# A change to a kernel

A Trainium2 kernel in raw Bass. Each change is traced through the code before it is run; then its result is given, and at the end why.

## The inputs

From the reference program:

~~~python
kernel_name = 'mk_conv_preact_d1_conv_nchw128_846b3b'
_drawn_inputs = setup_inputs
def setup_inputs(seed: int = 0):
    np.random.seed(seed)
    _w = jnp.asarray
    def _rec_inputs():
        import jax
        import jax.numpy as jnp
        _gk = jax.random.key(seed)
        x = -0.0001142 + 0.9999 * jax.random.normal(jax.random.fold_in(_gk, 1), (64, 128, 36, 100), jnp.float32)
        return x
    x = _rec_inputs()
    def _L0_conv_setup():
        import jax, jax.numpy as jnp
        import numpy as np
        B, C, H, W = (64, 128, 36, 100)
        KSZ = 9
        PAD = 4
        key = jax.random.key(seed)
        k1, k2 = jax.random.split(key, 2)
        x = jax.random.normal(k1, (B, C, H, W), dtype=jnp.float32)
        kernel = jax.random.normal(k2, (C, KSZ, 1, C), dtype=jnp.float32) * 0.02
        bias = jnp.zeros((C,), dtype=jnp.float32)
        return {'x': x, 'kernel': kernel, 'bias': bias}
    _L0_conv_all = _L0_conv_setup()
    _L0_conv_in = {k: v for k, v in _L0_conv_all.items() if k in ('kernel', 'bias', )}
    del _L0_conv_all
    return {
        "x": x,
        "L0_conv_kernel": _L0_conv_in["kernel"],
        "L0_conv_bias": _L0_conv_in["bias"],
    }
def setup_inputs(seed=0):
    import zlib
    import numpy as np
    out = dict(_drawn_inputs(seed))
    spreads = {'L0_conv_bias': (0.0, 0.1)}
    factors = {}
    for name, (base, spread) in spreads.items():
        noise = np.random.default_rng([zlib.crc32(name.encode()), seed]).standard_normal(out[name].shape)
        drawn = base * np.exp(spread * noise) if base else spread * noise
        out[name] = jnp.asarray(drawn.astype(out[name].dtype))
    for name, factor in factors.items():
        out[name] = (out[name] * factor).astype(out[name].dtype)
    return out
~~~

## The kernel

This version passes the check below.

~~~python
import concourse.bass as bass
from concourse import mybir
from contextlib import ExitStack
def conv_scan_kernel(nc: bass.Bass, x: bass.AP, taps: bass.AP, bias: bass.AP, out: bass.AP):
    f32 = mybir.dt.float32
    ALU = mybir.AluOpType
    ACT = mybir.ActivationFunctionType
    IMAGES, C, H, W = x.shape
    TAPS = taps.shape[1]
    PAD = TAPS // 2
    NORM_GROUP = 4
    EPS = 1e-5
    CHAINS = (0, 1)
    G = 8
    GROUPS = IMAGES // (len(CHAINS) * G)
    ROWS = GROUPS * H
    M = 3
    BLOCKS = TAPS // M
    STREAMS = 2 * M - 1
    U = W // M + 1
    K = U
    S = G * K
    PLANE = S + 2
    R = 3
    CHUNKS = H // R
    ALL_CHUNKS = GROUPS * CHUNKS
    XS, NS = 3, 2
    HALF = H // 2 * W
    PIECES = 4
    PIECE = HALF // PIECES
    SLOTS, FIRST_SLOTS = 4, 7
    BN = 2 * PIECES * 6
    AGGREGATE, MEANS, VARIANCES, SCALES = 29, 30, 31, 32
    LANES = (0, 1)
    LEAD = 2
    STEPS = ROWS + LEAD
    MIDDLE = G // 2
    HALVES = ((0, MIDDLE), (MIDDLE, G))
    def work(lane, step):
        if step < LEAD:
            return (0, step) + HALVES[lane]
        if step < ROWS:
            return (lane, step - LEAD * lane, 0, G)
        return (1, step - LEAD) + HALVES[lane]
    def step_of(c, n):
        return n + LEAD * c
    def sources(lane, step):
        c, n, lo, hi = work(lane, step)
        if n % H == 0:
            return []
        return [(s, max(lo, a), min(hi, b)) for s in LANES for sc, sn, a, b in [work(s, step - 1)]
                if sc == c and max(lo, a) < min(hi, b)]
    def readers(lane, step):
        return [r for r in LANES if step + 1 < STEPS and lane in [s for s, _, _ in sources(r, step + 1)]]
    def before_next_group(c, step):
        g, r = divmod(step - LEAD * c, H)
        return (g, r) if g + 1 < GROUPS else None
    readings = {step: [] for step in range(STEPS)}
    def read_from(c, g, first):
        step = first
        for j in range(2 * G):
            for squares in (False, True):
                while len(readings[step]) == (3 if step < H and step % R == 1 else 2):
                    step += 1
                readings[step].append((c, g, j, squares))
    read_from(0, 1, LEAD + 1)
    read_from(1, 1, LEAD + 1)
    for g in range(2, GROUPS):
        read_from(1, g, H * (g - 1) - 4)
        read_from(0, g, H * (g - 1) + AGGREGATE - 2 * G)
    def norm_part(c, k, at):
        if c == 0 and k == 1:
            return (0, G) if at == R - 1 else (0, 0)
        return ((0, 3), (3, 6), (6, 8))[at]
    x_view = x.rearrange("b c h w -> c b (h w)")
    out_view = out.rearrange("b c h w -> c b (h w)")
    def first_image(c, g):
        return (c * GROUPS + g) * G
    ctx = ExitStack()
    with ctx:
        def sb(name, shape, dt=f32):
            return ctx.enter_context(nc.sbuf_tensor(name, shape, dt))
        def sem(name):
            return ctx.enter_context(nc.semaphore(name))
        def per_chain(make, name):
            return [make(f"{name}{c}") for c in CHAINS]
        def per_lane(make, name):
            return [make(f"{name}{lane}") for lane in LANES]
        xr = per_chain(lambda n: sb(n, [C, XS, G, R * W]), "xr")
        xn = per_chain(lambda n: sb(n, [C, NS, R, M, S]), "xn")
        positive = per_lane(lambda n: sb(n, [C, G, W]), "positive")
        z = per_lane(lambda n: sb(n, [C, 7 * PLANE]), "z")
        e = per_lane(lambda n: sb(n, [C, M, S]), "e")
        middle = per_lane(lambda n: sb(n, [C, 2, S]), "middle")
        ends = per_lane(lambda n: sb(n, [C, 2, S]), "ends")
        plus_one = per_lane(lambda n: sb(n, [C, G, U]), "plus_one")
        part = per_lane(lambda n: sb(n, [C, 2, G, U]), "part")
        w = sb("w", [C, STREAMS, BLOCKS, C])
        bias_col = sb("bias_col", [C, 1])
        stat_in = sb("stat_in", [C, SLOTS, HALF])
        bn = sb("bn", [C, G, BN])
        mean_var = per_chain(lambda n: sb(n, [C, G, 2]), "mean_var")
        minus_base = per_chain(lambda n: sb(n, [C, G]), "minus_base")
        sums = per_chain(lambda n: sb(n, [C, 2, 2, G]), "sums")
        sum_work = per_chain(lambda n: sb(n, [C, 5, G]), "sum_work")
        unused = sb("unused", [C, 2, HALF], mybir.dt.bfloat16)
        stat = per_chain(lambda n: sb(n, [C, 6, G]), "stat")
        norm = per_chain(lambda n: sb(n, [C, 2, 2, G]), "norm")
        group_mean = sb("group_mean", [C, C])
        warm = sb("warm", [C, 1])
        def bank(name):
            return ctx.enter_context(nc.psum_tensor(name, [C, 512], f32))
        one_ps = bank("one_ps")
        minus_ps = bank("minus_ps")
        y_ps = per_lane(lambda n: ctx.enter_context(nc.psum_tensor(n, [C, M, 512], f32)), "y_ps")
        mean_ps, variance_ps = one_ps[:, 0:G], one_ps[:, G:2 * G]
        spare = xr[1][:, XS - 1, :, :].rearrange("p g n -> p (g n)")
        w_raw = spare[:, 0:TAPS * C].rearrange("p (t j o) -> p j t o", t=BLOCKS, j=M)
        w_work = spare[:, TAPS * C:TAPS * C + 2 * BLOCKS * C].rearrange("p (i t o) -> p i t o", i=2, t=BLOCKS)
        weights_loaded = sem("weights_loaded")
        x_loaded = [[sem(f"x_loaded{c}_{s}") for s in range(XS)] for c in CHAINS]
        x_stored = [[sem(f"x_stored{c}_{s}") for s in range(XS)] for c in CHAINS]
        stat_loaded = [sem(f"stat_loaded{s}") for s in range(FIRST_SLOTS)]
        stat_taken = [sem(f"stat_taken{s}") for s in range(FIRST_SLOTS)]
        sum_taken = sem("sum_taken")
        mask_cleared = sem("mask_cleared")
        mask_ready = sem("mask_ready")
        pads_cleared = sem("pads_cleared")
        rows_cleared = sem("rows_cleared")
        rows_copied = sem("rows_copied")
        weights_step = sem("weights_step")
        planes_written = sem("planes_written")
        one_done = per_lane(sem, "one_done")
        one_taken = per_lane(sem, "one_taken")
        minus_done = per_lane(sem, "minus_done")
        ends_done = per_lane(sem, "ends_done")
        part_ready = per_lane(sem, "part_ready")
        y02_ready = per_lane(sem, "y02_ready")
        y1_ready = per_lane(sem, "y1_ready")
        q_ready = per_lane(sem, "q_ready")
        e_ready = per_lane(sem, "e_ready")
        f_ready = per_lane(sem, "f_ready")
        middle_ready = per_lane(sem, "middle_ready")
        e2_ready = per_lane(sem, "e2_ready")
        ends_ready = per_lane(sem, "ends_ready")
        plane0_read = per_lane(sem, "plane0_read")
        positive_ready = per_lane(sem, "positive_ready")
        row_final = per_lane(sem, "row_final")
        norm_ready = per_chain(sem, "norm_ready")
        first_normalised = sem("first_normalised")
        first_norm_ready = sem("first_norm_ready")
        base_taken = per_chain(sem, "base_taken")
        sums_step = per_chain(sem, "sums_step")
        stats_step = per_chain(sem, "stats_step")
        mean_in = per_chain(sem, "mean_in")
        mean_out = per_chain(sem, "mean_out")
        var_in = per_chain(sem, "var_in")
        var_out = per_chain(sem, "var_out")
        var_eps = per_chain(sem, "var_eps")
        root_ready = per_chain(sem, "root_ready")
        warmed = sem("warmed")
        block = ctx.enter_context(nc.Block())
        def x_row(c, n, lo, hi):
            k, r = divmod(n, R)
            return xr[c][:, k % XS, lo:hi, r * W:(r + 1) * W]
        def xn_row(c, n, lo, hi):
            k, r = divmod(n, R)
            return xn[c][:, k % NS, r, :, K * lo:K * hi]
        D = (PLANE, 2 * PLANE, 1, PLANE + 1, 2 * PLANE + 1)
        F2, F1 = 3 * PLANE, 4 * PLANE
        def plane(lane, at, lo, hi):
            return z[lane][:, at + K * lo:at + K * hi]
        def planes(lane, first, second, lo, hi):
            apart, at = second - first, first + K * lo
            return z[lane][:, at:at + 2 * apart].rearrange("p (i n) -> p i n", n=apart)[:, :, 0:K * (hi - lo)]
        def planes3(lane, lo, hi):
            return z[lane][:, 1:1 + M * PLANE].rearrange("p (m n) -> p m n", n=PLANE)[:, :, K * lo:K * hi]
        def by_image(a):
            return a.rearrange("p (g k) -> p g k", k=K)
        def image_planes(c, k, b):
            rows = xr[c][:, k % XS, b, :].rearrange("p (r w) -> p r w", w=W)
            at = K * b
            return ((rows[:, :, 0:W:M], xn[c][:, k % NS, :, 0, at:at + U]),
                    (rows[:, :, 1:W].rearrange("p r (k m) -> p r m k", m=M)[:, :, 0:2, :],
                     xn[c][:, k % NS, :, 1:M, at:at + U - 1]))
        FIRST_NORM = ((0, 2), (4, 6))
        FIRST_NORM_1 = (0, 4)
        half_slot, half_use, half_behind = {}, {}, {}
        CHUNK_OF_SLOT = {SLOTS: (0, 2), SLOTS + 1: (1, 1), SLOTS + 2: (1, 2)}
        WEIGHTS_SLOT = FIRST_SLOTS - 1
        uses, latest = [0] * FIRST_SLOTS, [None] * FIRST_SLOTS
        def half_in(slot):
            if slot < SLOTS:
                return stat_in[:, slot, :]
            c, k = CHUNK_OF_SLOT[slot]
            return xr[c][:, k, :, :].rearrange("p g n -> p (g n)")[:, 0:HALF]
        def place_half(c, g, j, slot):
            half_slot[c, g, j] = slot
            half_use[c, g, j] = uses[slot]
            half_behind[c, g, j] = latest[slot]
            uses[slot] += 1
            latest[slot] = (c, g, j)
        FIRST_ORDER = list(range(2 * G - 4)) + [2 * G - 4, 2 * G - 2, 2 * G - 3, 2 * G - 1]
        FREE_ORDER = (6, 4, 5, 0, 1, 2, 3)
        for i, j in enumerate(FIRST_ORDER):
            place_half(0, 0, j, i % WEIGHTS_SLOT)
        for i, j in enumerate(FIRST_ORDER):
            place_half(1, 0, j, FREE_ORDER[i % FIRST_SLOTS])
        last_first = list(latest)
        for c in CHAINS:
            for g in range(1, GROUPS):
                for j in range(2 * G):
                    place_half(c, g, j, 2 * c + j % 2)
        COPIED = (2, 1)
        def copies_by(c, b):
            return G * c + b + 1
        def loads_of(c, k):
            return len(range(k % XS, k + 1, XS)) - (k % XS < COPIED[c])
        def summed(c, g):
            return range(G) if g else range(0, G, 2)
        def summed_before(c, g):
            return sum(len(summed(c, i)) for i in range(g))
        STAT_STEPS = 8
        SUM_STEPS = 3
        WEIGHT_STEPS = 6
        WEIGHTS_BEHIND = 9
        @block.sync
        def _(sp):
            def slot_free(slot, behind):
                if behind:
                    c, g, j = behind
                    sp.wait_ge(stat_taken[slot], half_use[behind] + 1)
                    if g == 0 and j % 2 == 0:
                        sp.wait_ge(rows_copied, copies_by(c, j // 2))
                elif slot == WEIGHTS_SLOT:
                    sp.wait_ge(weights_step, WEIGHT_STEPS)
            def load_half(c, g, j):
                slot = half_slot[c, g, j]
                b, half = divmod(j, 2)
                slot_free(slot, half_behind[c, g, j])
                sp.dma_start(
                    half_in(slot),
                    x_view[:, first_image(c, g) + b, half * HALF:(half + 1) * HALF],
                ).then_inc(stat_loaded[slot], 16)
            def load(c, k):
                g, part = divmod(k, CHUNKS)
                if k >= XS:
                    sp.wait_ge(x_stored[c][k % XS], 16 * (k // XS))
                sp.dma_start(
                    xr[c][:, k % XS, :, :],
                    x_view[:, first_image(c, g):first_image(c, g) + G, part * R * W:(part + 1) * R * W],
                ).then_inc(x_loaded[c][k % XS], 16)
            def store(c, k):
                g, part = divmod(k, CHUNKS)
                last = {}
                for n in range(R * k, R * (k + 1)):
                    for lane in LANES:
                        if work(lane, step_of(c, n))[0] == c:
                            last[lane] = step_of(c, n)
                for lane in last:
                    sp.wait_ge(row_final[lane], last[lane] + 1)
                sp.dma_start(
                    out_view[:, first_image(c, g):first_image(c, g) + G, part * R * W:(part + 1) * R * W],
                    xr[c][:, k % XS, :, :],
                ).then_inc(x_stored[c][k % XS], 16)
            for j in FIRST_ORDER[:WEIGHTS_BEHIND]:
                load_half(0, 0, j)
            sp.dma_start(spare[:, 0:TAPS * C], taps.rearrange("c k one o -> c (k one o)")).then_inc(weights_loaded, 16)
            sp.dma_start(bias_col[:, :], bias.rearrange("(c one) -> c one", one=1)).then_inc(weights_loaded, 16)
            for j in FIRST_ORDER[WEIGHTS_BEHIND:]:
                load_half(0, 0, j)
            for j in FIRST_ORDER:
                load_half(1, 0, j)
            for slot in range(SLOTS, FIRST_SLOTS):
                c, k = CHUNK_OF_SLOT[slot]
                slot_free(slot, last_first[slot])
                load(c, k)
            for c in CHAINS:
                for j in range(2):
                    load_half(c, 1, j)
            for step in range(STEPS):
                for c, g, j, squares in readings[step]:
                    if squares and j + 2 < 2 * G:
                        load_half(c, g, j + 2)
                for c in CHAINS:
                    at = before_next_group(c, step)
                    if at and at[1] == AGGREGATE and at[0] + 2 < GROUPS:
                        for j in range(2):
                            load_half(c, at[0] + 2, j)
                for c in CHAINS:
                    k, part = divmod(step - LEAD * c, R)
                    if part == 0 and 0 < k <= ALL_CHUNKS:
                        store(c, k - 1)
                    if part == R - 2 and 0 < k <= ALL_CHUNKS - XS:
                        load(c, k - 1 + XS)
            g, part = divmod(ALL_CHUNKS - 1, CHUNKS)
            for r in range(R):
                step = step_of(1, R * (ALL_CHUNKS - 1) + r)
                for lane in LANES:
                    if work(lane, step)[0] == 1:
                        sp.wait_ge(row_final[lane], step + 1)
                first = (part * R + r) * W
                sp.dma_start(
                    out_view[:, first_image(1, g):first_image(1, g) + G, first:first + W],
                    x_row(1, R * (ALL_CHUNKS - 1) + r, 0, G),
                ).then_inc(x_stored[1][(ALL_CHUNKS - 1) % XS], 16)
            for c in CHAINS:
                for s in range(XS):
                    count = len(range(s, ALL_CHUNKS, XS))
                    if c == 1 and s == (ALL_CHUNKS - 1) % XS:
                        count += R - 1
                    sp.wait_ge(x_stored[c][s], 16 * count)
        @block.gpsimd
        def _(pool):
            nc.gpsimd.memset(group_mean[:, :], 1.0 / NORM_GROUP).then_inc(mask_cleared, 1)
            blocks = group_mean[:, :].rearrange("p (a b) -> p a b", b=NORM_GROUP)
            pool.wait_ge(mask_cleared, 1)
            nc.gpsimd.affine_select(out=blocks, in_=blocks, compare_op=ALU.is_ge, fill=0.0, base=0,
                                    pattern=[[-NORM_GROUP, C // NORM_GROUP], [0, NORM_GROUP]],
                                    channel_multiplier=1).then_inc(mask_cleared, 1)
            pool.wait_ge(mask_cleared, 2)
            nc.gpsimd.affine_select(out=blocks, in_=blocks, compare_op=ALU.is_ge, fill=0.0,
                                    base=NORM_GROUP - 1,
                                    pattern=[[NORM_GROUP, C // NORM_GROUP], [0, NORM_GROUP]],
                                    channel_multiplier=-1).then_inc(mask_ready, 1)
            def clear_rows(c):
                nc.gpsimd.memset(xn[c][:, :, :, :, :], 0.0).then_inc(rows_cleared, 1)
            def copy_rows(c, b):
                slot, count = half_slot[c, 0, 2 * b], COPIED[c]
                pool.wait_ge(stat_loaded[slot], 16 * (half_use[c, 0, 2 * b] + 1))
                nc.gpsimd.tensor_copy(
                    xr[c][:, 0:count, b, :],
                    half_in(slot)[:, 0:count * R * W].rearrange("p (k n) -> p k n", k=count),
                ).then_inc(rows_copied, 1)
            def final(lane, step):
                c, n, lo, hi = work(lane, step)
                pool.wait_ge(positive_ready[lane], step + 1)
                if step + 1 < STEPS:
                    pool.wait_ge(ends_ready[1] if lane else middle_ready[1], step + 2)
                nc.gpsimd.tensor_tensor(x_row(c, n, lo, hi), positive[lane][:, lo:hi, :], x_row(c, n, lo, hi),
                                        ALU.add).then_inc(row_final[lane], 1)
            clear_rows(0)
            for b in range(G):
                copy_rows(0, b)
            clear_rows(1)
            for b in range(5):
                copy_rows(1, b)
            final(0, 0)
            for b in range(5, G):
                copy_rows(1, b)
            final(1, 0)
            for step in range(1, STEPS):
                for lane in LANES:
                    final(lane, step)
        @block.tensor
        def _(pe):
            def products(bank, weight, moving, start=False, stop=False):
                return nc.tensor.matmul(bank, weight, moving, start=start, stop=stop,
                                        skip_group_check=True)
            def blocks_of(bank, i, stream, images, first, end, onto=False):
                for t in (1, 0, 2):
                    lo, hi = max(first, 1 - t), min(end, U + 1 - t)
                    last = products(by_image(bank[:, 0:S])[:, images, lo - first:hi - first], w[:, i, t, :],
                                    by_image(stream)[:, images, lo + t - 1:hi + t - 1],
                                    not onto and t == 1, t == BLOCKS - 1)
                return last
            def middle_products(lane, step):
                _, _, lo, hi = work(lane, step)
                other, other_step = 1 - lane, step if lane else step - 1
                pe.wait_ge(e_ready[lane], step + 1)
                if step:
                    pe.wait_ge(plane0_read[lane], step)
                blocks_of(y_ps[lane][:, 0, :], 3, e[lane][:, 1, :], slice(lo, hi), 0, U)
                pe.wait_ge(middle_ready[lane], step + 1)
                if other_step >= 0:
                    pe.wait_ge(one_taken[other], other_step + 1)
                blocks_of(one_ps, 1, middle[lane][:, 0, :], slice(lo, hi), 0, U).then_inc(one_done[lane], 1)
                if other_step >= 0:
                    pe.wait_ge(part_ready[other], 2 * other_step + 2)
                blocks_of(minus_ps, 2, middle[lane][:, 1, :], slice(lo, hi), 0, U).then_inc(minus_done[lane], 1)
            def end_products(lane, step):
                _, _, lo, hi = work(lane, step)
                pe.wait_ge(y02_ready[lane], step + 1)
                pe.wait_ge(ends_ready[lane], step + 1)
                blocks_of(y_ps[lane][:, 2, :], 0, ends[lane][:, 0, :], slice(lo, hi), 1, U, onto=True)
                blocks_of(y_ps[lane][:, 1, :], 4, ends[lane][:, 1, :], slice(lo, hi), 0, U - 1,
                          onto=True).then_inc(ends_done[lane], 1)
            def average_means(c, g):
                pe.wait_ge(mean_in[c], g + 1)
                nc.tensor.matmul(mean_ps, group_mean[:, :], mean_var[c][:, :, 0],
                                 start=True, stop=True).then_inc(mean_out[c], 1)
            def average_variances(c, g):
                pe.wait_ge(var_in[c], g + 1)
                nc.tensor.matmul(variance_ps, group_mean[:, :], stat[c][:, 1, :],
                                 start=True, stop=True).then_inc(var_out[c], 1)
            def averages(step):
                for c in CHAINS:
                    at = before_next_group(c, step)
                    if at and at[1] in (MEANS, VARIANCES):
                        pe.wait_ge(one_taken[1], step + 1)
                        if at[1] == MEANS:
                            average_means(c, at[0] + 1)
                        else:
                            average_variances(c, at[0] + 1)
            def averages_read(step):
                for c in CHAINS:
                    at = before_next_group(c, step)
                    if at and at[1] == MEANS:
                        pe.wait_ge(var_in[c], at[0] + 2)
                    if at and at[1] == VARIANCES:
                        pe.wait_ge(var_eps[c], at[0] + 2)
            def stay_warm(count):
                for _ in range(count):
                    products(one_ps[:, 0:512], w[:, 0, 0, :], w[:, 0:2, 0:2, :], start=True, stop=True)
            pe.wait_ge(pads_cleared, 1)
            for lane in LANES:
                for j in range(1, M):
                    last = products(y_ps[lane][:, j, :], z[lane][:, 0:C], z[lane][:, 0:512], start=True, stop=True)
            last.then_inc(planes_written, 1)
            pe.wait_ge(mask_ready, 1)
            pe.wait_ge(weights_step, WEIGHT_STEPS)
            average_means(0, 0)
            average_variances(0, 0)
            pe.wait_ge(var_eps[0], 1)
            stay_warm(3)
            def first_averages_1():
                pe.wait_ge(one_taken[1], LEAD)
                average_means(1, 0)
                average_variances(1, 0)
                pe.wait_ge(var_eps[1], 1)
            for step in range(STEPS):
                if step == LEAD:
                    first_averages_1()
                middle_products(0, step)
                middle_products(1, step)
                averages(step)
                for lane in LANES:
                    end_products(lane, step)
                averages_read(step)
        @block.scalar
        def _(act):
            def normalise(c, k, first, end):
                g = k // CHUNKS
                if first == 0 and (c or k):
                    if loads_of(c, k):
                        act.wait_ge(x_loaded[c][k % XS], 16 * loads_of(c, k))
                    else:
                        act.wait_ge(rows_copied, copies_by(c, G - 1))
                    act.wait_ge(stats_step[c], STAT_STEPS * (g + 1))
                    if k >= NS:
                        for lane in LANES:
                            act.wait_ge(q_ready[lane], step_of(c, R * (k - NS + 1) - 1) + 1)
                for b in range(first, end):
                    for rows, rows_n in image_planes(c, k, b):
                        last = nc.scalar.activation(rows_n, rows, ACT.Identity,
                                                    scale=norm[c][:, g % 2, 0, b:b + 1],
                                                    bias=norm[c][:, g % 2, 1, b:b + 1])
                if end == G:
                    last.then_inc(norm_ready[c], 1)
                return last
            def take_one(lane, step):
                _, _, lo, hi = work(lane, step)
                act.wait_ge(one_done[lane], step + 1)
                if step:
                    act.wait_ge(part_ready[lane], 2 * step)
                nc.scalar.activation(plus_one[lane][:, lo:hi, :], by_image(one_ps[:, 0:S])[:, lo:hi, 0:U],
                                     ACT.Identity, bias=bias_col[:, 0:1]).then_inc(one_taken[lane], 1)
            def positive_part(lane, step):
                _, _, lo, hi = work(lane, step)
                for reader in readers(lane, step):
                    act.wait_ge(q_ready[reader], step + 2)
                if not readers(lane, step):
                    act.wait_ge(ends_done[lane], step + 1)
                    act.wait_ge(y1_ready[lane], step + 1)
                if step:
                    act.wait_ge(row_final[lane], step)
                nc.scalar.activation(positive[lane][:, lo:hi, 0:W:M],
                                     by_image(y_ps[lane][:, 0, 0:S])[:, lo:hi, 0:U],
                                     ACT.Relu).then_inc(plane0_read[lane], 1)
                nc.scalar.activation(
                    positive[lane][:, lo:hi, 1:W].rearrange("p g (k m) -> p m g k", m=M)[:, 0:2, :, :],
                    y_ps[lane][:, 1:M, 0:S].rearrange("p m (g k) -> p m g k", k=K)[:, :, lo:hi, 0:U - 1],
                    ACT.Relu).then_inc(positive_ready[lane], 1)
            taken = []
            def take_sum(c, g, j):
                b, half = divmod(j, 2)
                slot, use = half_slot[c, g, j], half_use[c, g, j]
                if g and j == 0:
                    act.wait_ge(mean_in[c], g)
                act.wait_ge(stat_loaded[slot], 16 * (use + 1))
                if half == 0:
                    nc.scalar.activation(minus_base[c][:, b:b + 1], half_in(slot)[:, 0:1], ACT.Copy,
                                         scale=-1.0).then_inc(base_taken[c], 1)
                    act.wait_ge(base_taken[c], summed_before(c, g) + summed(c, g).index(b) + 1)
                if taken:
                    act.wait_ge(sum_taken, len(taken))
                nc.scalar.activation(unused[:, 0, :], half_in(slot), ACT.Identity,
                                     bias=minus_base[c][:, b:b + 1],
                                     accum_out=sums[c][:, 0, half, b:b + 1]).then_inc(sum_taken, 1)
            def take_square_sum(c, g, j):
                b, half = divmod(j, 2)
                slot, use = half_slot[c, g, j], half_use[c, g, j]
                if taken:
                    act.wait_ge(stat_taken[taken[-1][0]], taken[-1][1] + 1)
                nc.scalar.activation(unused[:, 1, :], half_in(slot), ACT.Square,
                                     bias=minus_base[c][:, b:b + 1],
                                     accum_out=sums[c][:, 1, half, b:b + 1]).then_inc(stat_taken[slot], 1)
                taken.append((slot, use))
            def roots(c, g):
                act.wait_ge(var_eps[c], g + 1)
                nc.scalar.activation(stat[c][:, 3, :], stat[c][:, 2, :], ACT.Sqrt).then_inc(root_ready[c], 1)
            def read(c, g, j, squares):
                if squares:
                    take_square_sum(c, g, j)
                else:
                    take_sum(c, g, j)
            def normalised_in(step):
                early, mid, late = [], [], []
                for c in CHAINS:
                    k, at = divmod(step - LEAD * c, R)
                    if not 0 <= k < ALL_CHUNKS - 1:
                        continue
                    first, end = norm_part(c, k + 1, at)
                    if step >= ROWS:
                        mid.append((c, k + 1, first, end))
                    elif c == 0:
                        early.append((c, k + 1, first, min(first + 1, end)))
                        mid.append((c, k + 1, first + 1, end))
                    else:
                        split = first + (at == R - 1)
                        mid.append((c, k + 1, first, split))
                        late.append((c, k + 1, split, end))
                return [[part for part in parts if part[2] < part[3]] for parts in (early, mid, late)]
            def take_half(c, j):
                take_sum(c, 0, j)
                take_square_sum(c, 0, j)
            act.wait_ge(warmed, 1)
            nc.scalar.activation(warm[:, 0:1], warm[:, 0:1], ACT.Sqrt)
            halves_1 = [2 * b + half for b in summed(1, 0) for half in range(2)]
            for b in summed(0, 0):
                for half in range(2):
                    take_half(0, 2 * b + half)
            take_sum(1, 0, halves_1[0])
            roots(0, 0)
            take_square_sum(1, 0, halves_1[0])
            act.wait_ge(rows_cleared, 1)
            act.wait_ge(rows_copied, copies_by(0, G - 1))
            act.wait_ge(stats_step[0], STAT_STEPS)
            for first, end in FIRST_NORM:
                normalise(0, 0, first, end).then_inc(first_norm_ready, 1)
            take_sum(1, 0, halves_1[1])
            act.wait_ge(weights_loaded, 32)
            take_one(0, 0)
            take_square_sum(1, 0, halves_1[1])
            take_one(1, 0)
            take_half(1, halves_1[2])
            positive_part(0, 0)
            take_sum(1, 0, halves_1[3])
            positive_part(1, 0)
            take_square_sum(1, 0, halves_1[3])
            take_one(0, 1)
            take_sum(1, 0, halves_1[4])
            take_one(1, 1)
            take_square_sum(1, 0, halves_1[4])
            for j in halves_1[5:]:
                take_half(1, j)
            positive_part(0, 1)
            positive_part(1, 1)
            roots(1, 0)
            act.wait_ge(rows_cleared, len(CHAINS))
            normalise(1, 0, *FIRST_NORM_1).then_inc(first_norm_ready, 1)
            for step in range(LEAD, STEPS):
                early, mid, late = normalised_in(step)
                take_one(0, step)
                for c in CHAINS:
                    at = before_next_group(c, step)
                    if at and at[1] == SCALES:
                        roots(c, at[0] + 1)
                for reading in readings[step][:1]:
                    read(*reading)
                for part in early:
                    normalise(*part)
                take_one(1, step)
                for reading in readings[step][1:2]:
                    read(*reading)
                for part in mid:
                    normalise(*part)
                positive_part(0, step)
                for part in late:
                    normalise(*part)
                for reading in readings[step][2:]:
                    read(*reading)
                positive_part(1, step)
        @block.vector
        def _(dve):
            def clear(a):
                return nc.vector.memset(a, 0.0)
            clear(warm[:, :]).then_inc(warmed, 1)
            for lane in LANES:
                clear(z[lane][:, :])
                last = clear(y_ps[lane][:, 0, :])
            last.then_inc(pads_cleared, 1)
            def take_pieces(c, j, first=0, end=PIECES):
                b, half = divmod(j, 2)
                slot, use = half_slot[c, 0, j], half_use[c, 0, j]
                if first == 0:
                    dve.wait_ge(stat_loaded[slot], 16 * (use + 1))
                for at in range(first, end):
                    i = 6 * (half * PIECES + at)
                    last = nc.vector.bn_stats(bn[:, b, i:i + 6],
                                              half_in(slot)[:, at * PIECE:(at + 1) * PIECE])
                if end == PIECES:
                    last.then_inc(stat_taken[slot], 1)
            def channel_stats(c, g, end=True):
                images, count = summed(c, g), H * W
                of = slice(images.start, images.stop, images.step)
                base = SUM_STEPS * g
                total, mean, square = sum_work[c][:, 0:2, of], sum_work[c][:, 2, of], sum_work[c][:, 3, of]
                last = 2 * images[-1] + 1
                dve.wait_ge(stat_taken[half_slot[c, g, last]], half_use[c, g, last] + 1)
                nc.vector.tensor_tensor(total, sums[c][:, :, 0, of], sums[c][:, :, 1, of],
                                        ALU.add).then_inc(sums_step[c], 1)
                dve.wait_ge(sums_step[c], base + 1)
                nc.vector.tensor_scalar(mean, total[:, 0, :], 1.0 / count, None, ALU.mult).then_inc(sums_step[c], 1)
                dve.wait_ge(sums_step[c], base + 2)
                nc.vector.tensor_tensor(square, mean, mean, ALU.mult).then_inc(sums_step[c], 1)
                nc.vector.tensor_tensor(mean_var[c][:, of, 0], mean, minus_base[c][:, of], ALU.subtract)
                dve.wait_ge(sums_step[c], base + 3)
                last = nc.vector.scalar_tensor_tensor(mean_var[c][:, of, 1], total[:, 1, :], 1.0 / count, square,
                                                      ALU.mult, ALU.subtract)
                if end:
                    last.then_inc(mean_in[c], 1)
            def group_variance(c, g):
                base = STAT_STEPS * g
                dve.wait_ge(mean_out[c], g + 1)
                nc.vector.tensor_tensor(stat[c][:, 4, :], mean_var[c][:, :, 0], mean_ps,
                                        ALU.subtract).then_inc(stats_step[c], 1)
                nc.vector.tensor_scalar(stat[c][:, 0, :], mean_ps, -1.0, None, ALU.mult)
                dve.wait_ge(stats_step[c], base + 1)
                nc.vector.tensor_tensor(stat[c][:, 5, :], stat[c][:, 4, :], stat[c][:, 4, :],
                                        ALU.mult).then_inc(stats_step[c], 1)
                dve.wait_ge(stats_step[c], base + 2)
                nc.vector.tensor_tensor(stat[c][:, 1, :], stat[c][:, 5, :], mean_var[c][:, :, 1],
                                        ALU.add).then_inc(var_in[c], 1)
            def variance_eps(c, g):
                dve.wait_ge(var_out[c], g + 1)
                nc.vector.tensor_scalar(stat[c][:, 2, :], variance_ps, EPS, None,
                                        ALU.add).then_inc(var_eps[c], 1)
            def scale_and_shift(c, g):
                base = STAT_STEPS * g
                scale, shift = norm[c][:, g % 2, 0, :], norm[c][:, g % 2, 1, :]
                dve.wait_ge(root_ready[c], g + 1)
                nc.vector.reciprocal(stat[c][:, 4, :], stat[c][:, 3, :]).then_inc(stats_step[c], 1)
                dve.wait_ge(stats_step[c], base + 3)
                nc.vector.tensor_tensor(stat[c][:, 5, :], stat[c][:, 4, :], stat[c][:, 4, :],
                                        ALU.mult).then_inc(stats_step[c], 1)
                dve.wait_ge(stats_step[c], base + 4)
                nc.vector.tensor_tensor(stat[c][:, 3, :], stat[c][:, 5, :], stat[c][:, 2, :],
                                        ALU.mult).then_inc(stats_step[c], 1)
                dve.wait_ge(stats_step[c], base + 5)
                nc.vector.tensor_scalar(stat[c][:, 5, :], stat[c][:, 3, :], -0.5, 1.5, ALU.mult,
                                        ALU.add).then_inc(stats_step[c], 1)
                dve.wait_ge(stats_step[c], base + 6)
                nc.vector.tensor_tensor(scale, stat[c][:, 4, :], stat[c][:, 5, :],
                                        ALU.mult).then_inc(stats_step[c], 1)
                dve.wait_ge(stats_step[c], base + 7)
                nc.vector.tensor_tensor(shift, stat[c][:, 0, :], scale, ALU.mult).then_inc(stats_step[c], 1)
            def outer_outputs(lane, step):
                _, _, lo, hi = work(lane, step)
                one, minus = plus_one[lane][:, lo:hi, :], by_image(minus_ps[:, 0:S])[:, lo:hi, 0:U]
                t1, t2 = part[lane][:, 0, lo:hi, :], part[lane][:, 1, lo:hi, :]
                two, y_1, y_2 = (by_image(y_ps[lane][:, j, 0:S])[:, lo:hi, :] for j in range(M))
                dve.wait_ge(one_taken[lane], step + 1)
                dve.wait_ge(minus_done[lane], step + 1)
                if step:
                    dve.wait_ge(y1_ready[lane], step)
                nc.vector.tensor_tensor(t1, one, minus, ALU.add).then_inc(part_ready[lane], 1)
                nc.vector.tensor_tensor(t2, one, minus, ALU.subtract).then_inc(part_ready[lane], 1)
                dve.wait_ge(part_ready[lane], 2 * step + 1)
                if step:
                    dve.wait_ge(positive_ready[lane], step)
                nc.vector.scalar_tensor_tensor(y_1[:, :, 0:U - 1], two[:, :, 0:U - 1], 4.0, t1[:, :, 0:U - 1],
                                               ALU.mult, ALU.add)
                nc.vector.tensor_tensor(y_2[:, :, 0:U - 1], t1[:, :, 1:U], two[:, :, 1:U],
                                        ALU.add).then_inc(y02_ready[lane], 1)
            def inner_outputs(lane, step):
                _, _, lo, hi = work(lane, step)
                two = by_image(y_ps[lane][:, 0, 0:S])[:, lo:hi, 0:U]
                dve.wait_ge(part_ready[lane], 2 * step + 2)
                dve.wait_ge(y02_ready[lane], step + 1)
                nc.vector.scalar_tensor_tensor(two, two, 2.0, part[lane][:, 1, lo:hi, :], ALU.mult,
                                               ALU.add).then_inc(y1_ready[lane], 1)
            def input_row(lane, step):
                c, n, lo, hi = work(lane, step)
                if n >= R:
                    dve.wait_ge(norm_ready[c], n // R)
                if step:
                    dve.wait_ge(ends_ready[lane], step)
                if n % H == 0:
                    last = nc.vector.tensor_copy(planes3(lane, lo, hi), xn_row(c, n, lo, hi))
                for source, a, b in sources(lane, step):
                    dve.wait_ge(ends_done[source], step)
                    dve.wait_ge(y1_ready[source], step)
                    last = nc.vector.scalar_tensor_tensor(planes3(lane, a, b), y_ps[source][:, :, K * a:K * b], 0.0,
                                                          xn_row(c, n, a, b), ALU.max, ALU.add)
                last.then_inc(q_ready[lane], 1)
            def first_streams(lane, step):
                _, _, lo, hi = work(lane, step)
                at = slice(K * lo, K * hi)
                shape = [C, 2, K * (hi - lo)]
                dve.wait_ge(q_ready[lane], step + 1)
                nc.vector.tensor_tensor(e[lane][:, 0:2, at], planes(lane, D[0], D[1], lo, hi),
                                        planes(lane, D[2], D[3], lo, hi), ALU.subtract).then_inc(e_ready[lane], 1)
                nc.vector.tensor_tensor(planes(lane, F2, F1, lo, hi),
                                        plane(lane, D[2], lo, hi)[:, None, :].to_broadcast(shape),
                                        planes(lane, D[3], D[1], lo, hi), ALU.subtract).then_inc(f_ready[lane], 1)
            def last_streams(lane, step):
                _, _, lo, hi = work(lane, step)
                at = slice(K * lo, K * hi)
                shape = [C, 2, K * (hi - lo)]
                dve.wait_ge(f_ready[lane], step + 1)
                nc.vector.scalar_tensor_tensor(middle[lane][:, :, at], planes(lane, D[1], F1, lo, hi), 2.0,
                                               plane(lane, F2, lo, hi)[:, None, :].to_broadcast(shape),
                                               ALU.mult, ALU.add).then_inc(middle_ready[lane], 1)
            def last_difference(lane, step):
                _, _, lo, hi = work(lane, step)
                nc.vector.tensor_tensor(e[lane][:, 2, K * lo:K * hi], plane(lane, D[2], lo, hi),
                                        plane(lane, D[4], lo, hi), ALU.subtract).then_inc(e2_ready[lane], 1)
            def end_streams(lane, step):
                _, _, lo, hi = work(lane, step)
                at = slice(K * lo, K * hi)
                dve.wait_ge(e2_ready[lane], step + 1)
                nc.vector.scalar_tensor_tensor(ends[lane][:, :, at], e[lane][:, 0:2, at], 2.0, e[lane][:, 1:3, at],
                                               ALU.mult, ALU.subtract).then_inc(ends_ready[lane], 1)
            def small_statistics(c, step):
                at = before_next_group(c, step)
                if at and at[1] == AGGREGATE:
                    channel_stats(c, at[0] + 1)
                if at and at[1] == MEANS:
                    group_variance(c, at[0] + 1)
                if at and at[1] == VARIANCES:
                    variance_eps(c, at[0] + 1)
                if at and at[1] == SCALES:
                    scale_and_shift(c, at[0] + 1)
            def make_weights():
                a0, a1, a2 = (w_raw[:, j, :, :] for j in range(M))
                outer, mixed = w_work[:, 0, :, :], w_work[:, 1, :, :]
                dve.wait_ge(weights_loaded, 32)
                nc.vector.tensor_tensor(outer, a0, a2, ALU.add).then_inc(weights_step, 1)
                nc.vector.scalar_tensor_tensor(mixed, a2, 4.0, a0, ALU.mult, ALU.add).then_inc(weights_step, 1)
                nc.vector.tensor_scalar(w[:, 0, :, :], a0, 0.5, None, ALU.mult)
                nc.vector.tensor_copy(w[:, 4, :, :], a2)
                dve.wait_ge(weights_step, 2)
                nc.vector.tensor_tensor(w[:, 1, :, :], outer, a1, ALU.add).then_inc(weights_step, 1)
                nc.vector.tensor_tensor(w[:, 2, :, :], outer, a1, ALU.subtract).then_inc(weights_step, 1)
                nc.vector.scalar_tensor_tensor(w[:, 3, :, :], a1, 2.0, mixed, ALU.mult,
                                               ALU.add).then_inc(weights_step, 1)
                dve.wait_ge(weights_step, 5)
                nc.vector.tensor_scalar(w[:, 1, :, :], w[:, 1, :, :], 0.5, None, ALU.mult)
                nc.vector.tensor_scalar(w[:, 2, :, :], w[:, 2, :, :], 1.0 / 6.0, None, ALU.mult)
                nc.vector.tensor_scalar(w[:, 3, :, :], w[:, 3, :, :], -1.0 / 6.0, None,
                                        ALU.mult).then_inc(weights_step, 1)
            def put_together(c, images):
                dve.drain()
                for image in images:
                    last = nc.vector.bn_aggr(mean_var[c][:, image, :], bn[:, image, :])
                return last
            def normalise_first(c, images):
                for b in images:
                    for rows, rows_n in image_planes(c, 0, b):
                        last = nc.vector.tensor_scalar(rows_n, rows, norm[c][:, 0, 0, b:b + 1],
                                                       norm[c][:, 0, 1, b:b + 1], ALU.mult, ALU.add)
                last.then_inc(first_normalised, 1)
            def row_begins(lane, step):
                input_row(lane, step)
                first_streams(lane, step)
                last_streams(lane, step)
            def row_ends(step):
                outer_outputs(0, step)
                inner_outputs(0, step)
                last_difference(0, step)
                last_difference(1, step)
                end_streams(0, step)
                end_streams(1, step)
                outer_outputs(1, step)
                inner_outputs(1, step)
                for c in CHAINS:
                    small_statistics(c, step)
            pieced = [[b for b in range(G) if b not in summed(c, 0)] for c in CHAINS]
            for b in pieced[0]:
                take_pieces(0, 2 * b)
                if b == pieced[0][-1]:
                    put_together(0, pieced[0][:-1])
                take_pieces(0, 2 * b + 1)
                if b == pieced[0][1]:
                    make_weights()
            channel_stats(0, 0, end=False)
            put_together(0, pieced[0][-1:]).then_inc(mean_in[0], 1)
            halves_1 = [2 * b + half for b in pieced[1] for half in range(2)]
            group_variance(0, 0)
            variance_eps(0, 0)
            take_pieces(1, halves_1[0], 0, 1)
            scale_and_shift(0, 0)
            dve.wait_ge(rows_cleared, 1)
            dve.wait_ge(rows_copied, copies_by(0, G - 1))
            dve.wait_ge(stats_step[0], STAT_STEPS)
            for lane in LANES:
                normalise_first(0, range(FIRST_NORM[lane][1], HALVES[lane][1]))
            dve.wait_ge(planes_written, 1)
            for lane in LANES:
                dve.wait_ge(first_normalised, lane + 1)
                dve.wait_ge(first_norm_ready, lane + 1)
                row_begins(lane, 0)
            take_pieces(1, halves_1[0], 1, PIECES)
            row_ends(0)
            for lane in LANES:
                row_begins(lane, 1)
            take_pieces(1, halves_1[1])
            take_pieces(1, halves_1[2])
            row_ends(1)
            for j in halves_1[3:7]:
                take_pieces(1, j)
            put_together(1, pieced[1][:-1])
            take_pieces(1, halves_1[7])
            channel_stats(1, 0, end=False)
            put_together(1, pieced[1][-1:]).then_inc(mean_in[1], 1)
            input_row(0, LEAD)
            group_variance(1, 0)
            first_streams(0, LEAD)
            variance_eps(1, 0)
            last_streams(0, LEAD)
            scale_and_shift(1, 0)
            dve.wait_ge(rows_cleared, len(CHAINS))
            dve.wait_ge(rows_copied, copies_by(1, G - 1))
            dve.wait_ge(stats_step[1], STAT_STEPS)
            normalise_first(1, range(FIRST_NORM_1[1], G))
            dve.wait_ge(first_normalised, len(LANES) + 1)
            dve.wait_ge(first_norm_ready, len(LANES) + 1)
            row_begins(1, LEAD)
            for step in range(LEAD, STEPS):
                row_ends(step)
                if step + 1 < STEPS:
                    for lane in LANES:
                        row_begins(lane, step + 1)
def kernel(x, L0_conv_kernel, L0_conv_bias):
    import numpy as np
    import concourse.bacc as bacc
    from concourse import mybir
    from concourse.bass_utils import run_bass_kernel_spmd
    nc = bacc.Bacc("TRN2", target_bir_lowering=False, num_devices=1)
    arrays, args = {}, []
    for name, a in (("x", x), ("taps", L0_conv_kernel), ("bias", L0_conv_bias)):
        a = np.ascontiguousarray(a)
        arrays[f"in_{name}"] = a
        args.append(nc.dram_tensor(f"in_{name}", a.shape, mybir.dt.from_np(a.dtype), kind="ExternalInput").ap())
    out = nc.dram_tensor("out", arrays["in_x"].shape, mybir.dt.float32, kind="ExternalOutput").ap()
    conv_scan_kernel(nc, *args, out)
    r = run_bass_kernel_spmd(nc, [arrays], core_ids=[0])
    return r.results[0]["out"]
~~~

## The check

Each version is built for the chip and then run in the instruction-level simulator with its race detector on. The run must end, and the outputs must be finite and agree with the reference within bounds. A version can fail by a data race, a semaphore race, a deadlock, NaN or inf, wrong values, a read of memory that it has not written, or a refusal by the build. The simulator fills memory that was never written with NaN and refuses most reads of bytes that still belong to an earlier tile.

## Change 1, to the kernel above

~~~diff
--- before.py
+++ after.py
@@ -32,7 +32,7 @@
     BN = 2 * PIECES * 6
     AGGREGATE, MEANS, VARIANCES, SCALES = 29, 30, 31, 32
     LANES = (0, 1)
-    LEAD = 2
+    LEAD = 3
     STEPS = ROWS + LEAD
     MIDDLE = G // 2
     HALVES = ((0, MIDDLE), (MIDDLE, G))
@@ -68,9 +68,7 @@
     for g in range(2, GROUPS):
         read_from(1, g, H * (g - 1) - 4)
         read_from(0, g, H * (g - 1) + AGGREGATE - 2 * G)
-    def norm_part(c, k, at):
-        if c == 0 and k == 1:
-            return (0, G) if at == R - 1 else (0, 0)
+    def norm_part(at):
         return ((0, 3), (3, 6), (6, 8))[at]
     x_view = x.rearrange("b c h w -> c b (h w)")
     out_view = out.rearrange("b c h w -> c b (h w)")
@@ -148,6 +146,7 @@
         row_final = per_lane(sem, "row_final")
         norm_ready = per_chain(sem, "norm_ready")
         first_normalised = sem("first_normalised")
+        second_normalised = sem("second_normalised")
         first_norm_ready = sem("first_norm_ready")
         base_taken = per_chain(sem, "base_taken")
         sums_step = per_chain(sem, "sums_step")
@@ -339,16 +338,29 @@
                     pool.wait_ge(ends_ready[1] if lane else middle_ready[1], step + 2)
                 nc.gpsimd.tensor_tensor(x_row(c, n, lo, hi), positive[lane][:, lo:hi, :], x_row(c, n, lo, hi),
                                         ALU.add).then_inc(row_final[lane], 1)
+            def normalise_second(b):
+                for rows, rows_n in image_planes(0, 1, b):
+                    last = nc.gpsimd.tensor_scalar(rows_n, rows, norm[0][:, 0, 0, b:b + 1],
+                                                   norm[0][:, 0, 1, b:b + 1], ALU.mult, ALU.add)
+                last.then_inc(second_normalised, 1)
             clear_rows(0)
             for b in range(G):
                 copy_rows(0, b)
             clear_rows(1)
-            for b in range(5):
-                copy_rows(1, b)
+            copy_rows(1, 0)
+            copy_rows(1, 1)
+            pool.wait_ge(stats_step[0], STAT_STEPS)
+            for b in range(G):
+                normalise_second(b)
+                if b == MIDDLE:
+                    copy_rows(1, 2)
+            copy_rows(1, 3)
+            copy_rows(1, 4)
             final(0, 0)
-            for b in range(5, G):
-                copy_rows(1, b)
+            copy_rows(1, 5)
             final(1, 0)
+            copy_rows(1, 6)
+            copy_rows(1, 7)
             for step in range(1, STEPS):
                 for lane in LANES:
                     final(lane, step)
@@ -520,7 +532,7 @@
                     k, at = divmod(step - LEAD * c, R)
                     if not 0 <= k < ALL_CHUNKS - 1:
                         continue
-                    first, end = norm_part(c, k + 1, at)
+                    first, end = norm_part(at)
                     if step >= ROWS:
                         mid.append((c, k + 1, first, end))
                     elif c == 0:
@@ -562,10 +574,17 @@
             take_sum(1, 0, halves_1[4])
             take_one(1, 1)
             take_square_sum(1, 0, halves_1[4])
-            for j in halves_1[5:]:
-                take_half(1, j)
+            take_half(1, halves_1[5])
             positive_part(0, 1)
+            take_sum(1, 0, halves_1[6])
             positive_part(1, 1)
+            take_square_sum(1, 0, halves_1[6])
+            take_one(0, 2)
+            take_sum(1, 0, halves_1[7])
+            take_one(1, 2)
+            take_square_sum(1, 0, halves_1[7])
+            positive_part(0, 2)
+            positive_part(1, 2)
             roots(1, 0)
             act.wait_ge(rows_cleared, len(CHAINS))
             normalise(1, 0, *FIRST_NORM_1).then_inc(first_norm_ready, 1)
@@ -692,8 +711,10 @@
                                                ALU.add).then_inc(y1_ready[lane], 1)
             def input_row(lane, step):
                 c, n, lo, hi = work(lane, step)
-                if n >= R:
-                    dve.wait_ge(norm_ready[c], n // R)
+                if c == 0 and n // R == 1:
+                    dve.wait_ge(second_normalised, G)
+                elif n >= R:
+                    dve.wait_ge(norm_ready[c], n // R - (c == 0))
                 if step:
                     dve.wait_ge(ends_ready[lane], step)
                 if n % H == 0:
@@ -818,7 +839,12 @@
             take_pieces(1, halves_1[1])
             take_pieces(1, halves_1[2])
             row_ends(1)
-            for j in halves_1[3:7]:
+            for lane in LANES:
+                row_begins(lane, 2)
+            take_pieces(1, halves_1[3])
+            take_pieces(1, halves_1[4])
+            row_ends(2)
+            for j in halves_1[5:7]:
                 take_pieces(1, j)
             put_together(1, pieced[1][:-1])
             take_pieces(1, halves_1[7])
~~~

### Trace

1. Hunks in order.
- `LEAD = 3`: alters `STEPS`, `work`, `step_of`, `sources`, `before_next_group` and the starts `LEAD + 1` of `read_from`.
- `norm_part(at)`: the special case for chain 0 chunk 1 goes.
- New semaphore `second_normalised`.
- Pool: `normalise_second` reads `xr[0]` chunk 1 and `norm[0]`, writes `xn[0]` slot 1; the `copy_rows(1, b)` calls are respread.
- Scalar: the caller of `norm_part`; the prologue gains step 2 (`take_one`, `positive_part`).
- `input_row`: waits on `second_normalised` or a shifted `norm_ready`.
- Vector: the prologue gains row 2.

2. Geometry. `GROUPS` = 64/(2·8) = 4, `ROWS` = 144, `STEPS` = 147. Steps 0 to 2 split chain 0 rows 0 to 2 between the lanes; step 3 gives lane 0 row 3 and lane 1 chain 1 row 0; steps 144 to 146 split chain 1 rows 141 to 143. `before_next_group(1, 0..2)` gives r = 33, 34, 35, none of 29 to 32, so no statistics fire early.

3. `normalise_second`: is each operand written and legal? It is an SBUF-only `tensor_scalar` with two [C, 1] fp32 scalars, so GpSimd touches no PSUM. `pool.wait_ge(stats_step[0], STAT_STEPS)` needs 8, and `group_variance` gives 2 while `scale_and_shift` gives 6; all come from Vector. So `norm[0][:, 0]` is ready.

4. Are the Pool's own copies into `xr[0]` ordered before its reads? The Trainium skill's GPSIMD page warns about partitions another core wrote; here partitions match, but order by semaphore can be checked too. `copy_rows(1, 1)` waits for half j=2. SP issued it after the load at i=1, whose slot 4 is behind j=10, so after `rows_copied` ≥ 6: images 0 to 5 are covered. `copy_rows(1, 2)` waits for j=4 in slot 1, behind j=14, so `rows_copied` ≥ 8. It sits after b=4, before images 6 and 7 are normalised. Every read has a preceding completion.

5. `xn[0]` slot 1: the reader of row 3 waits `second_normalised` ≥ 8, and each b increments once, G = 8. The next writer is chunk 3 on Scalar, which waits `q_ready` ≥ step 5 + 1 = 6 on both lanes. Chunk 2 goes to slot 0 and waits `q_ready` ≥ 3. `normalised_in(3)` for chain 0 has k=1, so chunk 2 is the first `norm_ready[0]` increment, matching `n // R - 1` = 1 at row 6. Chain 1 has k=0 at step 3, chunk 1, count 1, matching `n // R`.

6. Can the new prologue starve? The last chain 1 halves wait for copies: i=15 (slot 4, behind j=8) needs `rows_copied` ≥ 13, which is `copy_rows(1, 4)`, before `final(0, 0)`. Scalar's j=12 and j=13 need slots freed by Vector's j=3, 6 and 7; j=3 and j=6 are taken in step 1, and j=7 follows `row_begins(lane, 2)`, which needs `ends_done` and `y1_ready` from step 1 only. `positive_part(0, 2)` waits `q_ready[0]` ≥ 4, given by `input_row(0, LEAD)` after `channel_stats(1, 0)`, whose j=13 Scalar took before. PE's `first_averages_1` waits `one_taken[1]` ≥ 3, given by `take_one(1, 2)`. The prologue advances.

7. Where do the readings land? `read_from(0, 1, 4)` and `read_from(1, 1, 4)` place 64 readings. Steps 4, 5, 6 take 3, 2, 2, so nine triples (steps 4 to 30) take 63 and the 64th falls at step 31. Chain 0's 32 end at step 17, before its aggregate at step 29. Chain 1's aggregate is now at 29 + 3 = 32, after 31. The reads for group 1 are in time.

8. What of the unchanged `read_from(1, g, H * (g - 1) - 4)`? For g=2 it starts at step 32, which is empty, so `readings[32]` = [(1, 2, 0, False), (1, 2, 0, True)]. `take_sum(1, 2, 0)` runs `if g and j == 0: act.wait_ge(mean_in[c], g)`, so Scalar waits `mean_in[1]` ≥ 2.

9. Who increments it? `put_together(1, ...)` gives 1 in the prologue. The second is `channel_stats(1, 1)`, called by `small_statistics(1, step)` when `divmod(step - 3, 36)` = (0, 29): step 32. With the earlier lead of 2 that was step 31, one step before the reading. Now both are in step 32, so order inside the step decides.

10. Scalar's order in step 32: `take_one(0, 32)`, then `readings[step][:1]`, which is the waiting `take_sum`, then the early part of chain 0, and only then `take_one(1, step)`. SCALES does not fire for either chain before that wait in a way that matters: chain 0 has r = 32 at this step, so `roots(0, 1)` runs first, waiting `var_eps[0]`, which Vector gave at step 31.

11. Vector's order in `row_ends(32)`: lane 0 outputs, the differences, `end_streams`, then `outer_outputs(1, 32)` with `dve.wait_ge(one_taken[lane], step + 1)`, i.e. `one_taken[1]` ≥ 33. `small_statistics` for the chains comes after that. `one_taken[1]` has 32 from steps 0 to 31, and its only incrementer is `take_one`, behind Scalar's blocked wait.

12. Is there an escape? Each engine's instruction stream takes its waits in program order, and `mean_in[1]` has no other writer. Scalar needs Vector's `channel_stats(1, 1)`; Vector needs Scalar's `take_one(1, 32)`. This cycle is closed on every schedule. The same pattern would recur at step 68 for g=3.

13. Anything earlier? PSUM: chain 1's first averages follow `one_taken[1]` ≥ 3, so `one_ps` is free; `positive_part` keeps its `q_ready` and `ends_done` waits. No race or refused operand turned up in steps 0 to 31.

14. Weighing: the new Pool normalisation is carefully ordered, but the extra lead step moved chain 1's aggregate onto the very step whose first Scalar reading depends on it. The forecast is a deadlock at step 32 between Scalar and Vector.

Verdict before the run: it deadlocks (chance of passing: 3 in 100).

### Result

The version deadlocked.

~~~text
DeadlockException: Deadlock detected!
simulate(): machine quiescent with 5 timeline(s) still parked — deadlock:
  Core 0: DVE waits for ACT, ACT waits for DVE.
  Core 0: DVE is stuck at I-14667 (EventSemaphore, just before kernel.py:696): one_taken1 (Sem138) is 32 and must be >= 33. ACT I-9353 (Activation, kernel.py:478) would add 1, but comes 7 instructions after I-9344, where ACT is stuck; 114 more instructions would add to it.
  Core 0: ACT is stuck at I-9344 (EventSemaphore, just before kernel.py:504): mean_in1 (Sem179) is 1 and must be >= 2. DVE I-14697 (TensorScalarPtr, kernel.py:648) would add 1, but comes 18 instructions after I-14667, where DVE is stuck; 2 more instructions would add to it.
  Core 0: PE is stuck at I-3122 (EventSemaphore, just before kernel.py:370): y02_ready1 (Sem146) is 32 and must be >= 33. DVE I-14673 (TensorTensor, kernel.py:703) would add 1, but comes 5 instructions after I-14667, where DVE is stuck; 114 more instructions would add to it.
  Core 0: SP is stuck at I-280 (DMACopy, kernel.py:240): stat_taken2 (Sem122) is 13 and must be >= 14. ACT I-9355 (Activation, kernel.py:517) would add 1, but comes 8 instructions after I-9344, where ACT is stuck; 15 more instructions would add to it.
  Core 0: PL is stuck at I-963 (EventSemaphore, just before kernel.py:339): positive_ready0 (Sem163) is 32 and must be >= 33. ACT I-9363 (Activation, kernel.py:492) would add 1, but comes 15 instructions after I-9344, where ACT is stuck; 114 more instructions would add to it.
~~~

## Trying a fix

Steps 8 to 12 found it: ACT stuck at mean_in1 1 of 2, DVE at one_taken1 32 of 33. `H * (g - 1) - 4` ignores `LEAD`; chain 1's group g readings must start one step after its aggregate, at 33 and 69.

~~~diff
--- before.py
+++ after.py
@@ -67,5 +67,5 @@
     read_from(1, 1, LEAD + 1)
     for g in range(2, GROUPS):
-        read_from(1, g, H * (g - 1) - 4)
+        read_from(1, g, H * (g - 2) + LEAD + AGGREGATE + 1)
         read_from(0, g, H * (g - 1) + AGGREGATE - 2 * G)
     def norm_part(at):
~~~

At step 33 `take_sum(1, 2, 0)` needs only Vector's step 32, and SP issues halves 0 and 1 before half 2. Group 2's chain 1 readings end at step 48, chain 0's start at 49; for group 3 they end at 84 and start at 85, so every aggregate is in time. The unseen part is the tail: row 141 opens a chunk at step 144, where `norm_ready[1]` reaches 47 in step 143. The counts fit. Chance of passing: 92 in 100.

The patched version passed the check.

The patched version passed, not run on a chip. The patch cures the fault and drops no wait; it gives up one step of start for chain 1's later readings. "must start" is too strong: 33 and 69 are the earliest safe starts, not shown to be the only ones. "needs only Vector's step 32" is false too: `take_sum` also waits on `stat_loaded`. Moving that reading behind `take_one(1, step)` would not do alone, since SP would stay stuck.

## Why change 1 failed

The rule is the code's: a group's first reading waits on `mean_in`, which protects `sums` and `minus_base`, and each stream meets its waits in program order. In the earlier kernel `LEAD = 2` put the aggregate one step ahead of the first reading.

The shared step also closes a second cycle, in the loads. SP runs `for c, g, j, squares in readings[step]` before its aggregate loop. The squares reading of half 0 therefore makes it call `load_half(1, 2, 2)` before `load_half(1, 2, 0)`. Slot 2 had 5 uses in group 0 and 8 in group 1, so SP waits for a 14th, the squares of half 0, which SP has yet to load. SP is not merely parked behind Scalar. The later start puts the loads of halves 0 and 1 a step ahead and opens both cycles.

A chip would hang too (not run): the Trainium skill's page "Debugging Trainium Hangs" names unsatisfiable semaphore waits as a cause of hangs.

The trace in hindsight. Steps 8 to 12 decided it and hold. The first result settles that the prologue advances, as the run reached step 32. The recurrence at step 68 was never run in the failing version; the patched version moves that start to 69 too, and it passed. The trace did not name the second cycle, in SP's order of loads. SP's line of the message shows the wait, `stat_taken2` at 13 of 14; that the load of half 0 comes after it is read from the code.

To carry over. When a constant that shifts one chain's schedule changes, recompute every start step written as a bare offset, such as `H * (g - 1) - 4`, against the shifted event it waits for. If both land in one step, compare the order inside that step on every engine that uses it, the one that issues the loads included.
